# A change to a kernel

A Trainium2 kernel in Tile for eight cores. Each change is traced through the code before it is run; then its result is given, and at the end why.

## The inputs

From the reference program:

~~~python
kernel_name = 'mk_macaron_d1_jaxref_r4_d8c627'
~~~

The reference program's inputs, by name, type and shape, before any split over the cores:

~~~text
L0_attn_resid: bfloat16 [4, 1024, 512]
L0_attn_norm_w: bfloat16 [512]
L0_attn_W_skip: bfloat16 [512, 1024]
L0_attn_W_in: bfloat16 [512, 1024]
L0_attn_conv_w: bfloat16 [4, 1, 1024]
L0_attn_conv_b: bfloat16 [1024]
L0_attn_W_delta_1: bfloat16 [1024, 128]
L0_attn_W_delta_2: bfloat16 [128, 1024]
L0_attn_b_delta_2: bfloat16 [1024]
L0_attn_W_B: bfloat16 [1024, 16]
L0_attn_W_C: bfloat16 [1024, 16]
L0_attn_A_log: bfloat16 [1024, 16]
L0_attn_W_D: bfloat16 [1024]
L0_attn_W_out: bfloat16 [1024, 512]
L0_ffn_W_up: bfloat16 [2048, 512]
L0_ffn_W_gate: bfloat16 [2048, 512]
L0_ffn_W_down: bfloat16 [512, 2048]
~~~

## The kernel

This version passes the check below. Lines that stand in the diff are not repeated here, as marked.

~~~python
import numpy as np
import concourse.bass as bass
from concourse import mybir
bf = mybir.dt.bfloat16
f32 = mybir.dt.float32
A = mybir.AluOpType
AF = mybir.ActivationFunctionType
AX = mybir.AxisListType
RG = [list(range(8))]
AB = ("core_a", "core_b")
ABH = ("core_a", "core_b", "hbm")
# ... lines 12 to 17 stand in the diff
        "L0_attn_W_skip": (None, "hbm"),
        "L0_attn_W_in": (None, "hbm"),
        "L0_attn_conv_w": (None, None, "hbm"),
        "L0_attn_conv_b": ("hbm",),
        "L0_attn_W_delta_1": ("hbm", None),
        "L0_attn_W_delta_2": (None, "hbm"),
        "L0_attn_b_delta_2": ("hbm",),
        "L0_attn_W_B": ("hbm", None),
        "L0_attn_W_C": ("hbm", None),
        "L0_attn_A_log": ("hbm", None),
        "L0_attn_W_D": ("hbm",),
        "L0_attn_W_out": ("hbm", None),
        "L0_ffn_W_up": (ABH, None),
        "L0_ffn_W_gate": (ABH, None),
        "L0_ffn_W_down": (None, ABH),
    }
def kernel(tc, ins, outs):
    nc = tc.nc
    V, G, S, P = nc.vector, nc.gpsimd, nc.scalar, nc.tensor
    out = outs[0]
    sb = tc.sbuf_pool(name="const", bufs=1)
    with (
        tc.sbuf_pool(name="const", bufs=1) as cp,
        tc.sbuf_pool(name="work", bufs=2) as wp,
        tc.sbuf_pool(name="hp", bufs=3) as hp,
        tc.psum_pool(name="ps", bufs=4) as ps,
        tc.psum_pool(name="psb", bufs=3) as psb,
        tc.psum_pool(name="psy", bufs=1) as psy,
    ):
        def allgather(dst, src):
            with tc.collective(replica_groups=RG, shared_outs=[dst], sems=1) as cc:
                inc = cc.remote_dma_broadcast_einops(
                    dst, src, remote_sem=cc.sems[0], repeat="R p f -> S p R f")
                cc.wait_inc(cc.sems[0], inc, acquire=[dst])
        ta = wp.tile([128, 8, 512], bf, name="ta", tag="rv", bufs=2)
        tb = wp.tile([128, 8, 512], bf, name="tb", tag="rv", bufs=2)
        tq1 = wp.tile([128, 2048], bf, name="tq1", tag="dB", bufs=4)
        tq2 = wp.tile([128, 2048], bf, name="tq2", tag="dB", bufs=4)
        wu = ta[:, 0:2, :]
        wg = ta[:, 2:4, :]
        wd = ta[:, 4:6, :].rearrange("p a (b e) -> p (a b) e", e=256)
        junk = ta[:, 6:8, :].rearrange("p a d -> p (a d)")
        nc.sync.dma_start(out=wu, in_=ins["L0_ffn_W_up"].rearrange("(a p) d -> p a d", p=128))
        nc.scalar.dma_start(out=wg, in_=ins["L0_ffn_W_gate"].rearrange("(a p) d -> p a d", p=128))
        nc.sync.dma_start(out=wd, in_=ins["L0_ffn_W_down"].rearrange("(a p) e -> p a e", p=128))
        par_sp = nc.sync.partition_id() % 2
        xs = []
        resid = ins["L0_attn_resid"]
        for c, (st, L) in enumerate(CHUNKS):
            T = L // 2
            xc = cp.tile([128, 512], bf, name=f"x{c}")
            nc.sync.dma_start(
                out=xc[:], in_=resid[0, st:st + L, :].rearrange("(j t) d -> j t d", j=2)[bass.ds(par_sp, 1), :, :].rearrange("j t d -> (j t) d"))
            xs.append(xc)
        par_v = nc.vector.partition_id() % 2
        pb_v = (nc.vector.partition_id() // 2) * 2
        ident = cp.tile([128, 128], bf, name="ident")
        idn = nc.inline_tensor(np.eye(128, dtype=np.float32))
        nc.gpsimd.dma_start(out=ident[:], in_=idn[:])
        ones = cp.tile([128, 128], f32, name="ones")
        G.memset(ones[:], 1.0)
        negh = cp.tile([128, 1], f32, name="negh")
        G.memset(negh[:], -0.5)
        stats = cp.tile([128, 3], f32, name="stats")
        V.tensor_reduce(out=stats[:, 0:1], in_=wu.rearrange("p a d -> p (a d)"), op=A.add, axis=AX.X, apply_absolute_value=True)
        S.activation(junk, wg.rearrange("p a d -> p (a d)"), AF.Abs, accum_out=stats[:, 1:2])
        V.tensor_reduce(out=stats[:, 2:3], in_=wd.rearrange("p a d -> p (a d)"), op=A.add, axis=AX.X, apply_absolute_value=True)
        stall = cp.tile([128, 8, 3], f32, name="stall")
        allgather(stall[:], stats[:])
        raws = []
        for iw, (w, na, nb) in enumerate(((wu, 2, 4), (wg, 2, 4), (wd, 4, 2))):
            pt = ps.tile([128, 1024], bf, name="pt", tag="w")
            for b_ in range(nb):
                for a_ in range(na):
                    k_ = b_ * na + a_ if iw == 2 else a_ * nb + b_
                    P.transpose(pt[:, k_ * 128:(k_ + 1) * 128], w[:, a_, b_ * 128:(b_ + 1) * 128], ident[:])
            raw = tb[:, iw * 2:iw * 2 + 2, :].rearrange("p a d -> p (a d)")
            S.copy(raw, pt[:])
            raws.append(raw)
        pst = ps.tile([128, 24], f32, name="pst", tag="w")
        P.matmul(pst[:], ones[:], stall[:].rearrange("p r k -> p (r k)"), start=True, stop=True)
        tot = cp.tile([128, 3], f32, name="tot")
        V.tensor_reduce(out=tot[:], in_=pst[:].rearrange("p (r k) -> p k r", k=3), op=A.add, axis=AX.X)
        scl = cp.tile([128, 3], f32, name="scl")
        V.tensor_scalar(out=scl[:], in0=tot[:], scalar1=1.0 / (2048 * 512), scalar2=1e-8, op0=A.mult, op1=A.add)
        thr = cp.tile([128, 3], f32, name="thr")
        V.tensor_scalar(out=thr[:], in0=scl[:], scalar1=0.5, scalar2=None, op0=A.mult)
        nthr = cp.tile([128, 3], f32, name="nthr")
        V.tensor_scalar(out=nthr[:], in0=scl[:], scalar1=-0.5, scalar2=None, op0=A.mult)
        fs = cp.tile([128, 1], f32, name="fs")
        V.tensor_scalar(out=fs[:], in0=scl[:, 0:1], scalar1=scl[:, 1:2], scalar2=0.25, op0=A.mult, op1=A.mult)
        V.tensor_scalar(out=fs[:], in0=fs[:], scalar1=scl[:, 2:3], scalar2=None, op0=A.mult)
        q1 = tq1[:]
        q2 = tq2[:, 0:1024]
        wq1 = cp.tile([128, 2, 8, 1024], bf, name="wq1")
        wq2 = cp.tile([128, 8, 1024], bf, name="wq2")
        def quant(dst, src, tmp, k):
            V.tensor_scalar(out=tmp, in0=src, scalar1=nthr[:, k:k + 1], scalar2=None, op0=A.is_lt)
            V.scalar_tensor_tensor(out=dst, in0=src, scalar=thr[:, k:k + 1], in1=tmp, op0=A.is_gt, op1=A.subtract)
        for a_ in range(2):
            for k in range(2):
                quant(q1[:, a_ * 1024 + k * 512:a_ * 1024 + (k + 1) * 512], raws[k][:, a_ * 512:(a_ + 1) * 512],
                      (junk, tq2[:, 1024:2048])[k][:, a_ * 512:(a_ + 1) * 512], k)
            allgather(wq1[:, a_, :, :], q1[:, a_ * 1024:(a_ + 1) * 1024])
        quant(q2, raws[2], tb[:, 6:8, :].rearrange("p a d -> p (a d)"), 2)
        allgather(wq2[:], q2)
        vrow = wp.tile([8, 512], bf, name="vrow", tag="th")
        nc.scalar.dma_start(out=vrow[0:4, :], in_=ins["L0_attn_conv_w"].rearrange("k o e -> k (o e)"))
        nc.scalar.dma_start(out=vrow[4:5, :], in_=ins["L0_attn_conv_b"][:].unsqueeze(0))
        nc.scalar.dma_start(out=vrow[5:6, :], in_=ins["L0_attn_b_delta_2"][:].unsqueeze(0))
        nc.scalar.dma_start(out=vrow[6:7, :], in_=ins["L0_attn_W_D"][:].unsqueeze(0))
        nc.scalar.dma_start(out=vrow[7:8, :], in_=ins["L0_attn_norm_w"][:].unsqueeze(0))
        win = cp.tile([128, 4, 512], bf, name="win")
        wsk = cp.tile([128, 4, 512], bf, name="wsk")
        w1 = cp.tile([128, 4, 128], bf, name="w1")
        w2 = cp.tile([128, 512], bf, name="w2")
        wbc = cp.tile([128, 4, 32], bf, name="wbc")
        alog = cp.tile([128, 4, 16], bf, name="alog")
        wout = cp.tile([128, 4, 512], bf, name="wout")
        cbm = cp.tile([128, 512], bf, name="cbm")
        G.memset(cbm[:], 0.0)
        nc.scalar.dma_start(out=win[:], in_=ins["L0_attn_W_in"].rearrange("(a p) e -> p a e", p=128))
        nc.scalar.dma_start(out=wsk[:], in_=ins["L0_attn_W_skip"].rearrange("(a p) e -> p a e", p=128))
        nc.scalar.dma_start(out=w1[:], in_=ins["L0_attn_W_delta_1"].rearrange("(a p) e -> p a e", p=128))
        nc.scalar.dma_start(out=w2[:], in_=ins["L0_attn_W_delta_2"][:, :])
        nc.scalar.dma_start(out=wbc[:, :, 0:16], in_=ins["L0_attn_W_B"].rearrange("(a p) e -> p a e", p=128))
        nc.scalar.dma_start(out=wbc[:, :, 16:32], in_=ins["L0_attn_W_C"].rearrange("(a p) e -> p a e", p=128))
        nc.scalar.dma_start(out=alog[:], in_=ins["L0_attn_A_log"].rearrange("(a p) e -> p a e", p=128))
        nc.scalar.dma_start(out=wout[:], in_=ins["L0_attn_W_out"].rearrange("(a p) e -> p a e", p=128))
        nc.scalar.dma_start(out=cbm[0:1, :], in_=ins["L0_attn_conv_b"][:].unsqueeze(0))
        pv = ps.tile([128, 4, 8], bf, name="pv", tag="w")
        for a_ in range(4):
            P.transpose(pv[:, a_, :], vrow[:, a_ * 128:(a_ + 1) * 128], ident[0:8, 0:8])
        vt = cp.tile([128, 4, 8], f32, name="vt")
        V.tensor_copy(vt[:], pv[:])
        wD = cp.tile([128, 4], f32, name="wD")
        G.tensor_scalar(out=wD[:], in0=vt[:, :, 6], scalar1=0.5, scalar2=None, op0=A.mult)
        for a_ in range(4):
            G.tensor_scalar(out=win[:, a_, :], in0=win[:, a_, :], scalar1=vt[:, a_, 7:8], scalar2=None, op0=A.mult)
            G.tensor_scalar(out=wsk[:, a_, :], in0=wsk[:, a_, :], scalar1=vt[:, a_, 7:8], scalar2=None, op0=A.mult)
        G.tensor_scalar(out=w1[:], in0=w1[:], scalar1=0.5, scalar2=None, op0=A.mult)
        G.tensor_scalar(out=wbc[:, :, 0:16], in0=wbc[:, :, 0:16], scalar1=0.5, scalar2=None, op0=A.mult)
        G.tensor_scalar(out=wbc[:, :, 16:32], in0=wbc[:, :, 16:32], scalar1=0.25, scalar2=None, op0=A.mult)
        A3 = cp.tile([128, 4, 16], f32, name="A3")
        S.activation(A3[:], alog[:], AF.Exp)
        V.tensor_scalar(out=A3[:], in0=A3[:], scalar1=-1.0, scalar2=None, op0=A.mult)
        dgw = cp.tile([128, 4, 4, 128], bf, name="dgw")
        dgD = cp.tile([128, 4, 128], bf, name="dgD")
        for et in range(NE):
            for k in range(4):
                V.tensor_scalar(out=dgw[:, et, k, :], in0=ident[:], scalar1=vt[:, et, k:k + 1], scalar2=None, op0=A.mult)
            V.tensor_scalar(out=dgD[:, et, :], in0=ident[:], scalar1=wD[:, et:et + 1], scalar2=None, op0=A.mult)
        onesb = cp.tile([128, 256], bf, name="onesb")
        G.memset(onesb[:], 1.0)
        bcp = cp.tile([128, 2, 128], bf, name="bcp")
        G.memset(bcp[:], 0.0)
        NA = 4
        abuf = []
        for i in range(NA):
            at = cp.tile([128, 2, 256], f32, name=f"a{i}")
            G.memset(at[:], 0.0)
            abuf.append(at)
# ... lines 180 to 251 stand in the diff
            else:
                V.tensor_copy(xp[:, :, 0:4], state[c - 1]["xp"][:, :, L:L + 4])
            cs["xp"] = xp
            V.tensor_copy(
                xp[:, :, 4:L + 4].rearrange("p k (j t) -> p j k t", j=2),
                rv[:, bass.ds(pb_v, 2), :].rearrange("p j (k t) -> p j k t", k=4))
            yield
        def stB(c):
            st, L = CHUNKS[c]
            cs = state[c]
            xp = cs["xp"]
# ... lines 263 to 285 stand in the diff
            for et in range(NE):
                P.matmul(p1[:, 0:256], w1[:, et, :], xi[:, et, :], start=(et == 0), stop=(et == 3))
# ... lines 288 to 293 stand in the diff
            for h2 in range(2):
                pk = ps.tile([128, 2, L], f32, name="pk", tag="w")
                for e2 in range(2):
# ... lines 297 to 338 stand in the diff
                if c == 0:
                    for n in range(NS):
                        V.tensor_scalar(out=dB[j][:, n, :], in0=ident[:], scalar1=bcp[:, j, n:n + 1], scalar2=None, op0=A.mult)
                else:
# ... lines 343 to 406 stand in the diff
            yg = cs["yg"]
            rr = []
            for j in range(2):
                s3 = wp.tile([128, 512], bf, name="s3", tag="s3")
# ... lines 411 to 423 stand in the diff
            o = wp.tile([128, 512], bf, name="o", tag="o", bufs=1)
            yield from ffn(x2, o)
            r4 = wp.tile([128, 8, 512], bf, name="r4", tag="rv", bufs=2)
            allgather(r4[:], o[:])
# ... lines 428 to 458 stand in the diff
~~~

## The check

Each version is built for the chip and then run in the instruction-level simulator with its race detector on. The run must end, and the outputs must be finite and agree with the reference within bounds. A version can fail by a data race, a semaphore race, a deadlock, NaN or inf, wrong values, a read of memory that it has not written, or a refusal by the build. The simulator fills memory that was never written with NaN and refuses most reads of bytes that still belong to an earlier tile. Tile gives a tile its slot at its first write; tiles of one tag take their slots in the order in which the code first writes them, while other ready work may be reordered; a deadlock over slots is found when the kernel is built.

## Change 1, to the kernel above

~~~diff
--- before.py
+++ after.py
@@ -12,6 +12,7 @@
 CHUNKS = [(0, 256), (256, 256), (512, 256), (768, 256)]
 NE = 4
 NS = 16
+HID = 1
 def input_shard_spec():
     return {
         "L0_attn_resid": (AB, None, None),
@@ -180,72 +181,81 @@
         hst = cp.tile([128, 4, 16], bf, name="hst")
         sgu = cp.tile([128, 1], f32, name="sgu")
         V.tensor_scalar(out=sgu[:], in0=scl[:, 0:1], scalar1=0.5, scalar2=None, op0=A.mult)
-        def ln_stats(x, tag):
+        def norm(x, xn):
             bs = wp.tile([128, 6], f32, name="bs", tag="bs")
             V.bn_stats(bs[:], x)
             mv = wp.tile([128, 2], f32, name="mv", tag="mv")
             V.bn_aggr(mv[:], bs[:])
-            ve = wp.tile([128, 1], f32, name="ve", tag="ve")
-            G.tensor_scalar(out=ve[:], in0=mv[:, 1:2], scalar1=1e-5, scalar2=None, op0=A.add)
             r = wp.tile([128, 1], f32, name="r", tag="r")
-            G.tensor_tensor(out=r[:], in0=ve[:], in1=negh[:], op=A.pow)
+            V.tensor_scalar(out=r[:], in0=mv[:, 1:2], scalar1=1e-5, scalar2=-0.5, op0=A.add, op1=A.pow)
+            V.tensor_scalar(out=xn, in0=x, scalar1=mv[:, 0:1], scalar2=r[:], op0=A.subtract, op1=A.mult)
             return mv, r
         def transposed(xn, dst):
             pt = ps.tile([128, 4, 128], bf, name="ptx", tag="w")
             for k in range(4):
                 P.transpose(pt[:, k, :], xn[:, k * 128:(k + 1) * 128], ident[:])
+            yield
             S.copy(dst, pt[:].rearrange("p k t -> p (k t)"))
+            yield
         def ffn(x, res):
-            mv, r = ln_stats(x[:], "f")
             xn = wp.tile([128, 512], bf, name="xn", tag="xn")
-            V.tensor_scalar(out=xn[:], in0=x[:], scalar1=mv[:, 0:1], scalar2=r[:], op0=A.subtract, op1=A.mult)
+            norm(x[:], xn[:])
+            yield
             xT = wp.tile([128, 512], bf, name="xT", tag="xT")
-            transposed(xn, xT[:])
-            yield
-            hid = wp.tile([128, 16, 128], bf, name="hid", tag="hid", bufs=1)
-            for g in range(4):
-                pu = ps.tile([128, 512], f32, name="pu", tag="w")
-                pg = ps.tile([128, 512], f32, name="pg", tag="w")
-                for off, pp in ((0, pu), (512, pg)):
-                    for i in range(4):
-                        mt = g * 4 + i
-                        for dk in range(4):
-                            c0 = off + dk * 128
-                            P.matmul(pp[:, i * 128:(i + 1) * 128], wq1[:, mt // 8, mt % 8, c0:c0 + 128], xT[:, dk * 128:(dk + 1) * 128], start=(dk == 0), stop=(dk == 3))
-                th = wp.tile([128, 512], bf, name="th", tag="th")
-                S.activation(th[:], pu[:], AF.Tanh, scale=sgu[:])
+            yield from transposed(xn, xT[:])
+            hid = wp.tile([128, 16, 128], bf, name="hid", tag="hid", bufs=HID)
+            def mm(g, off, pp):
+                for i in range(4):
+                    mt = g * 4 + i
+                    for dk in range(4):
+                        c0 = off + dk * 128
+                        P.matmul(pp[:, i * 128:(i + 1) * 128], wq1[:, mt // 8, mt % 8, c0:c0 + 128], xT[:, dk * 128:(dk + 1) * 128], start=(dk == 0), stop=(dk == 3))
+            def combine(g, th, pu, pg):
                 vv = wp.tile([128, 512], bf, name="vv", tag="vv")
                 V.scalar_tensor_tensor(out=vv[:], in0=th[:], scalar=1.0, in1=pu[:], op0=A.add, op1=A.mult)
                 V.tensor_tensor(out=hid[:, g * 4:(g + 1) * 4, :].rearrange("p m t -> p (m t)"), in0=vv[:], in1=pg[:], op=A.mult)
-                yield
+            prev = None
+            for g in range(4):
+                if prev:
+                    combine(*prev)
+                pu = ps.tile([128, 512], f32, name="pu", tag="w")
+                mm(g, 0, pu)
+                yield
+                th = wp.tile([128, 512], bf, name="th", tag="th")
+                S.activation(th[:], pu[:], AF.Tanh, scale=sgu[:])
+                pg = ps.tile([128, 512], f32, name="pg", tag="w")
+                mm(g, 512, pg)
+                yield
+                prev = (g, th, pu, pg)
+            combine(*prev)
             pd = ps.tile([128, 512], f32, name="pd", tag="w")
             for mt in range(16):
                 P.matmul(pd[:], hid[:, mt, :], wq2[:, mt % 8, (mt // 8) * 512:(mt // 8 + 1) * 512], start=(mt == 0), stop=(mt == 15))
+                if mt % 4 == 3:
+                    yield
             V.scalar_tensor_tensor(out=res[:], in0=pd[:], scalar=fs[:], in1=x[:], op0=A.mult, op1=A.add)
-            yield
         state = {}
         def stA(c):
             st, L = CHUNKS[c]
             cs = state.setdefault(c, {})
             x1 = wp.tile([128, 512], f32, name="x1", tag="x1", bufs=4)
             yield from ffn(xs[c], x1)
-            mv, r1 = ln_stats(x1[:], "m")
-            q_ = wp.tile([128, 1], f32, name="q_", tag="q_")
-            G.tensor_tensor(out=q_[:], in0=r1[:], in1=r1[:], op=A.mult)
-            G.tensor_scalar(out=q_[:], in0=q_[:], scalar1=mv[:, 1:2], scalar2=1e-5, op0=A.mult, op1=A.add)
-            r2 = wp.tile([128, 1], f32, name="r2", tag="r2")
-            G.tensor_tensor(out=r2[:], in0=q_[:], in1=negh[:], op=A.pow)
-            ln = wp.tile([128, 512], bf, name="ln", tag="ln", bufs=1)
-            V.tensor_scalar(out=ln[:], in0=x1[:], scalar1=mv[:, 0:1], scalar2=r1[:], op0=A.subtract, op1=A.mult)
+            ln = wp.tile([128, 512], bf, name="ln", tag="vv")
+            mv, r1 = norm(x1[:], ln[:])
+            q_ = wp.tile([128, 2], f32, name="q_", tag="q_")
+            V.tensor_scalar(out=q_[:, 0:1], in0=mv[:, 1:2], scalar1=r1[:], scalar2=r1[:], op0=A.mult, op1=A.mult)
+            V.tensor_scalar(out=q_[:, 1:2], in0=q_[:, 0:1], scalar1=1e-5, scalar2=-0.5, op0=A.add, op1=A.pow)
             xr = wp.tile([128, 512], bf, name="xr", tag="xn")
-            V.tensor_scalar(out=xr[:], in0=ln[:], scalar1=r2[:], scalar2=None, op0=A.mult)
-            xy = x1
-            G.tensor_tensor(out=xy[:], in0=x1[:], in1=ln[:], op=A.add)
-            cs["xy"] = xy
+            V.tensor_scalar(out=xr[:], in0=ln[:], scalar1=q_[:, 1:2], scalar2=None, op0=A.mult)
+            G.tensor_tensor(out=x1[:], in0=x1[:], in1=ln[:], op=A.add)
+            cs["xy"] = x1
+            yield
             s1 = wp.tile([128, 512], bf, name="s1", tag="s1")
-            transposed(xr, s1[:])
+            yield from transposed(xr, s1[:])
             rv = wp.tile([128, 8, 512], bf, name="rv", tag="rv", bufs=2)
             allgather(rv[:], s1[:])
+            yield
+            yield
             xp = wp.tile([128, 4, L + 4], bf, name="xp", tag="xp")
             if c == 0:
                 V.memset(xp[:, :, 0:4], 0.0)
@@ -263,23 +273,36 @@
             xi = wp.tile([128, 4, L], bf, name="xi", tag="xi")
             sk = wp.tile([128, 4, L], bf, name="sk", tag="sk")
             cs["sk"], cs["xi"] = sk, xi
-            for et in range(NE):
+            def silu2(dst, pp, name):
+                fl = pp[:].rearrange("p a l -> p (a l)")
+                th = wp.tile([128, 512], bf, name=name, tag="th")
+                S.activation(th[:], fl, AF.Tanh, scale=0.5)
+                yield
+                V.scalar_tensor_tensor(out=dst.rearrange("p a l -> p (a l)"), in0=th[:], scalar=1.0, in1=fl, op0=A.add, op1=A.mult)
+            def inproj(et):
                 px = ps.tile([128, L + 4], f32, name="px", tag="w")
                 for dk in range(4):
                     P.matmul(px[:], win[:, dk, et * 128:(et + 1) * 128], xp[:, dk, :], start=(dk == 0), stop=(dk == 3))
-                xe = wp.tile([128, L + 4], bf, name="xe", tag="xe")
-                S.copy(xe[:], px[:])
-                if et % 2 == 0:
-                    pc = ps.tile([128, 2, L], f32, name="pc", tag="w")
+                return px
+            def conv(et, pc, xe):
                 o = pc[:, et % 2, :]
                 P.matmul(o, cbm[:, et * 128:(et + 1) * 128], onesb[:, 0:L], start=True, stop=False)
                 for k in range(4):
                     P.matmul(o, dgw[:, et, k, :], xe[:, k + 1:k + 1 + L], start=False, stop=(k == 3))
+            px, pend, pc = inproj(0), None, None
+            yield
+            for et in range(NE):
+                xe = wp.tile([128, L + 4], bf, name="xe", tag="xe")
+                S.copy(xe[:], px[:])
+                if et + 1 < NE:
+                    px = inproj(et + 1)
+                yield
+                if et % 2 == 0:
+                    pc = ps.tile([128, 2, L], f32, name="pc", tag="w")
+                conv(et, pc, xe)
                 if et % 2 == 1:
-                    th = wp.tile([128, 512], bf, name="thc", tag="th")
-                    fl = pc[:].rearrange("p a l -> p (a l)")
-                    S.activation(th[:], fl, AF.Tanh, scale=0.5)
-                    V.scalar_tensor_tensor(out=xi[:, et - 1:et + 1, :].rearrange("p a l -> p (a l)"), in0=th[:], scalar=1.0, in1=fl, op0=A.add, op1=A.mult)
+                    yield
+                    yield from silu2(xi[:, et - 1:et + 1, :], pc, "thc")
             yield
             s2 = wp.tile([128, 320], bf, name="s2", tag="s2")
             p1 = ps.tile([128, 320], f32, name="p1", tag="w")
@@ -288,6 +311,7 @@
             for j in range(2):
                 for et in range(NE):
                     P.matmul(p1[:, 256 + j * 32:288 + j * 32], xi[:, et, j * 128:(j + 1) * 128], wbc[:, et, :], start=(et == 0), stop=(et == 3))
+            yield
             S.copy(s2[:], p1[:])
             r2v = wp.tile([128, 8, 320], bf, name="r2v", tag="rv", bufs=2)
             allgather(r2v[:], s2[:])
@@ -297,42 +321,24 @@
                     et = h2 * 2 + e2
                     for dk in range(4):
                         P.matmul(pk[:, e2, :], wsk[:, dk, et * 128:(et + 1) * 128], xp[:, dk, 4:], start=(dk == 0), stop=(dk == 3))
-                th = wp.tile([128, 512], bf, name="thk", tag="th")
-                fl = pk[:].rearrange("p a l -> p (a l)")
-                S.activation(th[:], fl, AF.Tanh, scale=0.5)
-                V.scalar_tensor_tensor(out=sk[:, h2 * 2:h2 * 2 + 2, :].rearrange("p a l -> p (a l)"), in0=th[:], scalar=1.0, in1=fl, op0=A.add, op1=A.mult)
-            yield
-            pair = r2v[:, bass.ds(pb_v, 2), :]
+                yield
+                yield from silu2(sk[:, h2 * 2:h2 * 2 + 2, :], pk, "thk")
+            yield
             d1 = wp.tile([128, 256], bf, name="d1", tag="d1")
             V.tensor_tensor(out=d1[:].unsqueeze(1), in0=r2v[:, bass.ds(pb_v, 1), 0:256], in1=r2v[:, bass.ds(pb_v + 1, 1), 0:256], op=A.add)
             V.tensor_tensor(out=bcp[:, :, 0:32].unsqueeze(1), in0=r2v[:, bass.ds(pb_v, 1), 256:320].rearrange("p r (j n) -> p r j n", j=2),
                             in1=r2v[:, bass.ds(pb_v + 1, 1), 256:320].rearrange("p r (j n) -> p r j n", j=2), op=A.add)
-            sa = wp.tile([128, 4, L], f32, name="sa", tag="sa", bufs=1)
-            dl = wp.tile([128, 4, L], f32, name="dl", tag="dl")
+            yield
+            pzs = []
             for h2 in range(2):
                 pz = ps.tile([128, 2, L], f32, name="pz", tag="w")
                 for e2 in range(2):
                     et = h2 * 2 + e2
                     P.matmul(pz[:, e2, :], w2[:, et * 128:(et + 1) * 128], d1[:], start=True, stop=True)
-                for e2 in range(2):
-                    et = h2 * 2 + e2
-                    S.activation(sa[:, et, :], pz[:, e2, :], AF.Abs, bias=vt[:, et, 5:6])
-                    S.activation(dl[:, et, :], pz[:, e2, :], AF.Relu, bias=vt[:, et, 5:6])
-            S.activation(sa[:], sa[:], AF.Exp, scale=-1.0)
-            S.activation(sa[:], sa[:], AF.Ln, bias=1.0)
-            E_ = V if c == 0 else G
-            E_.tensor_tensor(out=dl[:], in0=dl[:], in1=sa[:], op=A.add)
-            u = wp.tile([128, 4, L], bf, name="u", tag="u", bufs=1)
-            E_.tensor_tensor(out=u[:], in0=dl[:], in1=xi[:], op=A.mult)
-            cs["dl"] = dl
-            yield
-            uT = wp.tile([128, 2, 512], bf, name="uT", tag="uT")
-            pt = ps.tile([128, 2, 512], bf, name="ptu", tag="w")
-            for j in range(2):
-                for et in range(NE):
-                    P.transpose(pt[:, j, et * 128:(et + 1) * 128], u[:, et, j * 128:(j + 1) * 128], ident[:])
-            S.copy(uT[:], pt[:])
-            cs["uT"] = uT
+                pzs.append(pz)
+            pct = ps.tile([128, 256], bf, name="pct", tag="w")
+            for j in range(2):
+                P.transpose(pct[:, j * 128:(j + 1) * 128], bcp[:, j, :], ident[:])
             dB = []
             for j in range(2):
                 dB.append(wp.tile([128, 16, 128], bf, name="dB", tag="dB", bufs=4))
@@ -343,64 +349,116 @@
                     G.tensor_tensor(out=dB[j][:], in0=ident[:].unsqueeze(1).broadcast_to([128, NS, 128]),
                                     in1=bcp[:, j, 0:NS].unsqueeze(2).broadcast_to([128, NS, 128]), op=A.mult)
             cs["dB"] = dB
-            pct = ps.tile([128, 256], bf, name="pct", tag="w")
-            for j in range(2):
-                P.transpose(pct[:, j * 128:(j + 1) * 128], bcp[:, j, :], ident[:])
+            yield
             ct = wp.tile([128, 256], bf, name="ct", tag="ct", bufs=1)
             S.copy(ct[:], pct[:])
+            sa = wp.tile([128, 4, L], f32, name="sa", tag="sa", bufs=1)
+            dl = wp.tile([128, 4, L], f32, name="dl", tag="dl")
+            for et in range(NE):
+                pz = pzs[et // 2]
+                S.activation(sa[:, et, :], pz[:, et % 2, :], AF.Abs, bias=vt[:, et, 5:6])
+                S.activation(dl[:, et, :], pz[:, et % 2, :], AF.Relu, bias=vt[:, et, 5:6])
+            yield
+            S.activation(sa[:], sa[:], AF.Exp, scale=-1.0)
+            S.activation(sa[:], sa[:], AF.Ln, bias=1.0)
             cr = []
-            for n2 in range(8):
+            def cmm(n2):
                 if n2 % 4 == 0:
                     cr.append(wp.tile([128, 8, L], bf, name="cr", tag="cr", bufs=4))
                 pr = ps.tile([128, 2, L], f32, name="pr", tag="w")
                 for k in range(2):
                     n = 16 + n2 * 2 + k
                     P.matmul(pr[:, k, :], ident[:, n:n + 1].broadcast_to([128, 128]), ct[:], start=True, stop=True)
+                return n2, pr
+            def cev(n2, pr):
                 S.copy(cr[n2 // 4][:, n2 % 4 * 2:n2 % 4 * 2 + 2, :], pr[:])
-            cs["cr"] = cr
+            pr = cmm(0)
+            yield
+            V.tensor_tensor(out=dl[:], in0=dl[:], in1=sa[:], op=A.add)
+            u = wp.tile([128, 4, L], bf, name="u", tag="u", bufs=1)
+            V.tensor_tensor(out=u[:], in0=dl[:], in1=xi[:], op=A.mult)
+            cs["dl"] = dl
+            cev(*pr)
+            pr = cmm(1)
+            yield
+            uT = wp.tile([128, 2, 512], bf, name="uT", tag="uT")
+            pt = ps.tile([128, 2, 512], bf, name="ptu", tag="w")
+            for j in range(2):
+                for et in range(NE):
+                    P.transpose(pt[:, j, et * 128:(et + 1) * 128], u[:, et, j * 128:(j + 1) * 128], ident[:])
+            cev(*pr)
+            pr = cmm(2)
             if c > 0:
                 e0 = wp.tile([128, 4, 16], f32, name="e0", tag="e0", bufs=1)
-                G.tensor_tensor(out=e0[:], in0=A3[:], in1=dl[:, :, 0:1].broadcast_to([128, 4, 16]), op=A.mult)
-                S.activation(e0[:], e0[:], AF.Exp)
+                V.tensor_tensor(out=e0[:], in0=A3[:], in1=dl[:, :, 0:1].broadcast_to([128, 4, 16]), op=A.mult)
                 cs["e0"] = e0
             yield
-        def scan(c):
-            st, L = CHUNKS[c]
+            S.copy(uT[:], pt[:])
+            cs["uT"] = uT
+            cs["cr"] = cr
+            for n2 in range(3, 8):
+                cev(*pr)
+                pr = cmm(n2)
+                if n2 == 3 and c > 0:
+                    S.activation(e0[:], e0[:], AF.Exp)
+                yield
+            cev(*pr)
+            yield
+        NCH = len(CHUNKS)
+        items = [(c, et, q, s) for c in range(NCH) for et in range(NE) for q in range(4) for s in range(2)]
+        live = {}
+        cur = {}
+        def prep(i):
+            c, et, q, s = items[i]
+            L = CHUNKS[c][1]
             cs = state[c]
-            dl, uT, dB, cr = cs["dl"], cs["uT"], cs["dB"], cs["cr"]
-            yg = wp.tile([128, 4, L], bf, name="yg", tag="yg", bufs=1)
-            ia = 0
-            for et in range(NE):
-                py = psy.tile([128, L], f32, name="py", tag="y")
-                P.matmul(py[:], dgD[:, et, :], cs["xi"][:, et, :], start=True, stop=False)
-                if c > 0:
-                    v0 = wp.tile([128, 16], bf, name="v0", tag="v0")
-                    G.tensor_tensor(out=v0[:], in0=cs["e0"][:, et, :], in1=hst[:, et, :], op=A.mult)
-                for q in range(4):
-                    h = hp.tile([128, 4, L], bf, name="h", tag="h")
-                    for s in range(2):
-                        n0 = q * 4 + s * 2
-                        ub = psb.tile([128, 2, L], f32, name="ub", tag="ub")
-                        for j in range(2):
-                            P.matmul(ub[:, :, j * 128:(j + 1) * 128], uT[:, j, et * 128:(et + 1) * 128], dB[j][:, n0:n0 + 2, :], start=True, stop=(j == 1 or c == 0))
-                            if j == 0 and c > 0:
-                                P.matmul(ub[:, :, 0:1], ident[:], v0[:, n0:n0 + 2].unsqueeze(2), start=False, stop=True)
-                        at = abuf[ia % NA]
-                        ia += 1
-                        for k in range(2):
-                            S.activation(at[:, k, 1:L], dl[:, et, 1:L], AF.Exp, scale=A3[:, et, n0 + k:n0 + k + 1])
-                        V.tensor_tensor_scan(h[:, s * 2:s * 2 + 2, :].rearrange("p n l -> p (n l)"), at[:].rearrange("p n l -> p (n l)"),
-                                             ub[:].rearrange("p n l -> p (n l)"), 0.0, op0=A.mult, op1=A.add)
-                    if c < len(CHUNKS) - 1:
-                        G.tensor_copy(hst[:, et, q * 4:q * 4 + 4].unsqueeze(2), h[:, :, L - 1:L])
-                    hc = hp.tile([128, 4, L], bf, name="hc", tag="hc")
-                    eng = V if q == 3 else G
-                    eng.tensor_tensor(out=hc[:], in0=h[:], in1=cr[q // 2][:, q % 2 * 4:q % 2 * 4 + 4, :], op=A.mult)
-                    for k in range(4):
-                        P.matmul(py[:], ident[:], hc[:, k, :], start=False, stop=(q == 3 and k == 3))
-                    yield
-                V.tensor_tensor(out=yg[:, et, :], in0=py[:], in1=cs["sk"][:, et, :], op=A.mult)
-            cs["yg"] = yg
+            if c > 0 and q == 0 and s == 0:
+                v0 = wp.tile([128, 16], bf, name="v0", tag="v0")
+                V.tensor_tensor(out=v0[:], in0=cs["e0"][:, et, :], in1=hst[:, et, :], op=A.mult)
+                cs["v0"] = v0
+            n0 = q * 4 + s * 2
+            ub = psb.tile([128, 2, L], f32, name="ub", tag="ub")
+            for j in range(2):
+                P.matmul(ub[:, :, j * 128:(j + 1) * 128], cs["uT"][:, j, et * 128:(et + 1) * 128], cs["dB"][j][:, n0:n0 + 2, :], start=True, stop=(j == 1 or c == 0))
+                if j == 0 and c > 0:
+                    P.matmul(ub[:, :, 0:1], ident[:], cs["v0"][:, n0:n0 + 2].unsqueeze(2), start=False, stop=True)
+            at = abuf[i % NA]
+            for k in range(2):
+                S.activation(at[:, k, 1:L], cs["dl"][:, et, 1:L], AF.Exp, scale=A3[:, et, n0 + k:n0 + k + 1])
+            live[i] = (at, ub)
+        def accum(i):
+            c, et, q, s = items[i]
+            cs = state[c]
+            L = CHUNKS[c][1]
+            if q == 0:
+                cs["py"] = psy.tile([128, L], f32, name="py", tag="y")
+                P.matmul(cs["py"][:], dgD[:, et, :], cs["xi"][:, et, :], start=True, stop=False)
+            hc = live.pop(("hc", i))
+            for k in range(4):
+                P.matmul(cs["py"][:], ident[:], hc[:, k, :], start=False, stop=(q == 3 and k == 3))
+        def gate(i):
+            c, et, q, s = items[i]
+            cs = state[c]
+            if et == 0:
+                cs["yg"] = wp.tile([128, 4, CHUNKS[c][1]], bf, name="yg", tag="yg", bufs=2)
+            V.tensor_tensor(out=cs["yg"][:, et, :], in0=cs["py"][:], in1=cs["sk"][:, et, :], op=A.mult)
+        def scan(i):
+            c, et, q, s = items[i]
+            cs = state[c]
+            L = CHUNKS[c][1]
+            at, ub = live.pop(i)
+            if s == 0:
+                cur["h"] = hp.tile([128, 4, L], bf, name="h", tag="h")
+            h = cur["h"]
+            V.tensor_tensor_scan(h[:, s * 2:s * 2 + 2, :].rearrange("p n l -> p (n l)"), at[:].rearrange("p n l -> p (n l)"),
+                                 ub[:].rearrange("p n l -> p (n l)"), 0.0, op0=A.mult, op1=A.add)
+            if s == 1:
+                if c < NCH - 1:
+                    S.copy(hst[:, et, q * 4:q * 4 + 4].unsqueeze(2), h[:, :, L - 1:L])
+                hc = hp.tile([128, 4, L], bf, name="hc", tag="hc")
+                eng = V if q == 3 else G
+                eng.tensor_tensor(out=hc[:], in0=h[:], in1=cs["cr"][q // 2][:, q % 2 * 4:q % 2 * 4 + 4, :], op=A.mult)
+                live[("hc", i)] = hc
         def post(c):
             st, L = CHUNKS[c]
             cs = state[c]
@@ -411,13 +469,16 @@
                 po = ps.tile([128, 512], f32, name="po", tag="w")
                 for et in range(NE):
                     P.matmul(po[:], yg[:, et, j * 128:(j + 1) * 128], wout[:, et, :], start=(et == 0), stop=(et == 3))
+                yield
                 S.activation(s3[:], po[:], AF.Copy, scale=0.5)
                 r3 = wp.tile([128, 8, 512], bf, name="r3", tag="rv", bufs=2)
                 allgather(r3[:], s3[:])
                 rr.append(r3)
             yield
+            yield
+            yield
             x2 = cs["xy"]
-            tz = wp.tile([128, 2, 512], bf, name="tz", tag="tz", bufs=1)
+            tz = wp.tile([128, 2, 512], bf, name="tz", tag="o", bufs=1)
             for j in range(2):
                 V.tensor_tensor(out=tz[:, j:j + 1, :], in0=rr[j][:, bass.ds(pb_v, 1), :], in1=rr[j][:, bass.ds(pb_v + 1, 1), :], op=A.add)
             V.tensor_tensor(out=x2[:].unsqueeze(1), in0=cs["xy"][:].unsqueeze(1), in1=tz[:, bass.ds(par_v, 1), :], op=A.add)
@@ -428,31 +489,41 @@
             for b in range(4):
                 nc.sync.dma_start(out=out[b, st:st + L, :].rearrange("(j t) d -> t j d", j=2), in_=r4[:, 2 * b:2 * b + 2, :])
             yield
-        def drain(g):
-            for _ in g:
-                pass
-        NCH = len(CHUNKS)
-        A_N, B_N, POST_N = 7, 4, 8
-        def chain(*gs):
+        done = object()
+        def run(*gs):
+            gs = list(gs)
+            while gs:
+                gs = [g for g in gs if next(g, done) is not done]
+        def then(*gs):
             for g in gs:
                 yield from g
-        def weave(main, nmain, sides):
-            side, n, acc = chain(*[g for g, _ in sides]), sum(k for _, k in sides), 0.0
-            for _ in main:
-                acc += n / nmain
-                while acc >= 1.0:
-                    acc -= 1.0
-                    next(side, None)
-            drain(side)
-        drain(stA(0))
-        weave(stB(0), B_N, [(stA(1), A_N)])
-        for c in range(NCH):
-            sides = []
-            if c + 1 < NCH:
-                sides.append((stB(c + 1), B_N))
-            if c > 0:
-                sides.append((post(c - 1), POST_N))
-            if c + 2 < NCH:
-                sides.append((stA(c + 2), A_N))
-            weave(scan(c), 15, sides)
-        drain(post(NCH - 1))
+        E = mybir.EngineType
+        with tc.manual_schedule(engines={E.PE, E.Activation, E.DVE}):
+            run(stA(0))
+            run(stB(0), stA(1))
+            prep(0)
+            prep(1)
+            PER = 2 * 4 * NE
+            LAG = 2
+            sideF = then(stA(2), stA(3), *[post(c) for c in range(NCH - 1)])
+            sideB = None
+            for i, (c, et, q, s) in enumerate(items):
+                if i % PER == 0 and c + 1 < NCH:
+                    sideB = stB(c + 1)
+                if i % PER == PER - 2 and i + 2 < len(items):
+                    run(sideB)
+                if i + 2 < len(items):
+                    prep(i + 2)
+                scan(i)
+                k = i - LAG
+                if k >= 0 and items[k][3] == 1:
+                    accum(k)
+                if k >= 1 and items[k - 1][2:] == (3, 1):
+                    gate(k - 1)
+                next(sideB, None)
+                next(sideF, None)
+            n = len(items)
+            accum(n - 1)
+            gate(n - 1)
+            run(sideF)
+            run(post(NCH - 1))
~~~

### Trace

1. Hunks in order.
 - `HID = 1` feeds `bufs=HID` for `hid`, the same count as before.
 - `norm` replaces `ln_stats` and moves the add and pow to `V`. `ffn`, `transposed` and `stA` gain yields. `ln` takes tag "vv", and `q_` becomes [128, 2].
 - In `stB` the in-projection, `silu2`, `pzs`, `pct`, `cmm`/`cev` and `e0` are cut by yields. `e0` keeps tag "e0", `bufs=1`, and its multiply moves from `G` to `V`.
 - `scan` splits into `prep`, `accum`, `gate` and `scan` per item. `v0` moves to `V`, the `hst` copy moves to `S`, and `yg` gets `bufs=2`.
 - `post` gains yields, and `tz` takes tag "o".
 - The driver runs under `tc.manual_schedule(engines={E.PE, E.Activation, E.DVE})`, with `sideB` and `sideF` stepped once per item.

2. Operands. `V.tensor_scalar(... op0=A.add, op1=A.pow)` reads [128, 1] f32 SBUF and adds eps before the -0.5 power. `q_[:, 0:1]` is var·r·r, and then eps and the power follow, so the arithmetic matches the removed lines. The moved `V.tensor_tensor` for `v0` and `e0` reads SBUF only. The `S.copy` into `hst` is SBUF to SBUF. Nothing here puts PSUM on GpSimd.

3. Growth. `yg` adds one 2 KiB slot per partition, while `ln`, `tz`, `ve` and `r2` give space back. There is no net growth. PSUM stays at 4 + 3 + 1 = 8 banks, matching the eight the Trainium skill gives.

4. Tag "w", four slots. Can the weave need a fifth? `stB` holds at most `pz`, `pz`, `pct` at a yield, and `ffn` holds at most `pu`, `pg`. A fifth tile makes PE wait. If `pct` is fifth, it waits for `combine`, whose DVE inputs `pu`, `pg`, `th` all precede it. If `pg` is fifth, it waits for `S.copy(ct[:], pct[:])` or the Abs/Relu reads. The ACT work before those needs only scans whose `ub` went out two items earlier. No cycle closes.

5. Scan items. `abuf[i % 4]` at `prep(i+2)` waits for scan(i-2), already emitted. `ub` has three slots, for items i, i+1 and i+2, and `prep(i+2)` needs scan(i-1), also emitted. For `py` with one slot, gate(7) comes at i=10 and accum(9) at i=11. All of these close.

6. Tag "rv", two slots. `stB` yields: 1 after `inproj(0)`; 2 for et 0; 3, 4, 5 for et 1; 6 for et 2; 7, 8, 9 for et 3; 10 the plain yield; 11 after `p1`; 12 to 15 in the `pk` loop; 16; 17 after `d1`/`bcp`; 18 after `dB`; 19 after Abs/Relu; 20 after `cmm(0)`; 21 after `cmm(1)`; 22 after `e0`.
 For `stB(2)`, call n falls at i = 31 + n, so `r2v` is at i=43 and `d1` at i=48. `stA` yields 21 times, so `post(0)` starts at call 43 of `sideF`, i=42. It puts `r3` at i=43 and i=44, and `tz` at i=47. The second `r3` finds slots held by `r2v` and the first `r3`. Does `tz` before `d1` on DVE lock? The j=0 add needs only the first `r3` and frees it, the second then lands, and the j=1 add follows. No cycle.

7. Tag "e0", one slot. The writer in `stB` is `V.tensor_tensor(out=e0[:], in0=A3[:], ...)` under `if c > 0`. The reader is `V.tensor_tensor(out=v0[:], in0=cs["e0"][:, et, :], ...)`, run in `prep` for q=0, s=0 of every et. Does the next chunk's `e0` come after the last read of this one?
 - Chunk 0: `stB(1)` emits its `e0` at call 22, i=21. No earlier `e0` exists, so it gets the slot.
 - Chunk 1: items 32 to 63. `sideB = stB(2)` is made at i=32 and first called at the end of that iteration. Call 22 falls at i=53, so `e0` of chunk 2 is emitted at the end of iteration 53.
 - Reads of `e0` of chunk 1: items 32, 40, 48 and 56. `prep(56)` runs in iteration 54, since `prep(i + 2)` leads by two. That is the et=3 read, one iteration after the new `e0` write.

8. Consequence. The write of `e0` for chunk 2 needs the only slot, held by `e0` of chunk 1 until the et=3 `v0` has read it. Both instructions are on DVE, and `E.DVE` is in the manual schedule, which fixes that queue to the code's order. The write stands first and waits for a read behind it on the same queue. `run(sideB)` at i=62 is too late to matter. The cycle does not depend on timing. In the old code the `e0` multiply and `v0` were on `G`, which the scheduler placed.

9. Remaining: `yg` in `post`. `post` yields 2 + 3 + 15 + 1 = 21 times. `post(0)` takes calls 43 to 63, so `post(1)` starts at call 64, i=63. `gate(63)` runs when k - 1 = 63, at i=66. The `po` matmul of `post(1)` would then read `yg[:, 3, ...]` before anything wrote it, in the second, fresh `yg` slot. `post(2)` starts at i=84, while `gate(95)` is at i=98, so it is early too. This is a second real fault, but it shows only in a run.

10. Weighing. The `e0` cycle is certain under the fixed DVE order and is a slot deadlock, found at the build before the simulator starts. The early `yg` read would surface as an unwritten read only if the build passed. The forecast is that the build reports a deadlock over the single "e0" slot on the vector queue.

Verdict before the run: it deadlocks (chance of passing: 3 in 100).

### Result

The version deadlocked.

~~~text
concourse.bass_interp.DeadlockException: Deadlock detected!
Tile e0_2432 (needed by I-2433, InstTensorTensor from kernel.py::393) is waiting for a slot of tag 'e0' (without tag= or offset=, a tile's tag is its name) of pool 'work' (bufs=1); all of that tag's slots are held by e0_1565.
If the tiles on a line above must be live at the same time, raise bufs= for their tag or give some of them another tag.
Core 0, ins I-2454, InstTensorTensor from kernel.py::417 deadlocked waiting for instruction I-2433, InstTensorTensor from kernel.py::393 to start in instruction I-2454
Core 0, ins I-2457, InstMatmult from kernel.py::424 deadlocked waiting for instruction I-2454, InstTensorTensor from kernel.py::417 to complete in instruction I-2457
Core 0, ins I-2458, InstMatmult from kernel.py::422 deadlocked waiting for instruction I-2457, InstMatmult from kernel.py::424 to start in instruction I-2458
Core 0, ins I-2462, InstTensorScalarPtr from kernel.py::453 deadlocked waiting for instruction I-2454, InstTensorTensor from kernel.py::417 to start in instruction I-2462
Core 0, ins I-2466, InstMatmult from kernel.py::371 deadlocked waiting for instruction I-2458, InstMatmult from kernel.py::422 to start in instruction I-2466
Core 0, ins I-2467, InstMatmult from kernel.py::371 deadlocked waiting for instruction I-2466, InstMatmult from kernel.py::371 to start in instruction I-2467
Core 0, ins I-2468, InstActivation from kernel.py::403 deadlocked waiting for instruction I-2433, InstTensorTensor from kernel.py::393 to complete in instruction I-2468
Core 0, ins I-2470, InstTensorScalarPtr from kernel.py::215 deadlocked waiting for instruction I-2462, InstTensorScalarPtr from kernel.py::453 to start in instruction I-2470
Core 0, ins I-2471, InstTensorTensor from kernel.py::216 deadlocked waiting for instruction I-2470, InstTensorScalarPtr from kernel.py::215 to complete in instruction I-2471
Core 0, ins I-2473, InstMatmult from kernel.py::212 de
~~~

## Trying a fix

Steps 7 and 8 found it: e0_2432, first written by I-2433 (line 393), needs the slot of e0_1565, whose last `v0` read waits behind it. With one `e0` slot the write must follow `prep(56)`; moving it needs no space. Step 9's early `yg` read is mended too.

~~~diff
--- before.py
+++ after.py
@@ -389,8 +389,4 @@
             cev(*pr)
             pr = cmm(2)
-            if c > 0:
-                e0 = wp.tile([128, 4, 16], f32, name="e0", tag="e0", bufs=1)
-                V.tensor_tensor(out=e0[:], in0=A3[:], in1=dl[:, :, 0:1].broadcast_to([128, 4, 16]), op=A.mult)
-                cs["e0"] = e0
             yield
             S.copy(uT[:], pt[:])
@@ -400,5 +396,9 @@
                 cev(*pr)
                 pr = cmm(n2)
-                if n2 == 3 and c > 0:
+                if n2 == 4 and c > 0:
+                    e0 = wp.tile([128, 4, 16], f32, name="e0", tag="e0", bufs=1)
+                    V.tensor_tensor(out=e0[:], in0=A3[:], in1=dl[:, :, 0:1].broadcast_to([128, 4, 16]), op=A.mult)
+                    cs["e0"] = e0
+                if n2 == 5 and c > 0:
                     S.activation(e0[:], e0[:], AF.Exp)
                 yield
@@ -443,4 +443,5 @@
                 cs["yg"] = wp.tile([128, 4, CHUNKS[c][1]], bf, name="yg", tag="yg", bufs=2)
             V.tensor_tensor(out=cs["yg"][:, et, :], in0=cs["py"][:], in1=cs["sk"][:, et, :], op=A.mult)
+            cs["gated"] = et + 1
         def scan(i):
             c, et, q, s = items[i]
@@ -463,4 +464,6 @@
             st, L = CHUNKS[c]
             cs = state[c]
+            while cs.get("gated", 0) < NE:
+                yield
             yg = cs["yg"]
             rr = []
~~~

Chunk 2's `e0` write moves to call 24, i=55, after the last chunk-1 read at i=54; its Exp at i=56 precedes `prep(64)`. `post(1)` starts at i=66 and `post(2)` at i=98, each after its fourth gate. No tile grows. At i=81 `pg` is a fifth "w" tile, but the `ct` copy can free one. Untested collectives and SBUF room remain the risk. Chance of passing: 77 in 100.

The patched version stopped with an error in the simulator.

~~~text
concourse.bass_interp.WorkerFailure: Worker process crashed during simulation: 2 (exit code 1), 3 (exit code 1), 4 (exit code 1), 5 (exit code 1), 6 (exit code 1), 7 (exit code 1), 8 (exit code 1)
Worker 2 raised NotImplementedError: DVE TensorScalarPtr wait:S[DVE_88]>=4 out=[dt.float32@r_309_set:[[1, 128], [1, 1]]] in=[dt.float32@mv_307_set+1:[[2, 128], [1, 1]], 0.00001, -0.5] op0=AluOpType.add reverse0=False op1=AluOpType.pow reverse1=False apply_transpose=False is_tensor_scalar_addr=False is_scalar_tensor_tensor=False is_tensor_tensor_scan=False negate_second_output=False  update:S[DVE_88]++1 layer=timed_kernel: pow has no VectorE implementation on trn2 (neuron-cc rejects it); use GpSimd
(The other workers' errors are in this exception's `raised`, and on stderr.)
~~~

### A second try, on top of the first

The first try's build got through: the "e0" deadlock is gone, and a fault it hid now shows. Worker 2 stopped at a DVE TensorScalarPtr that writes `r_309` from column 1 of `mv_307` with 0.00001 and -0.5, add then pow. That is `norm`'s `V.tensor_scalar` with `op1=A.pow`, which change 1 put in place of the removed `G.tensor_tensor` against `negh`. The message says pow has no VectorE implementation on trn2 and names GpSimd. Step 2 passed the line for its arithmetic only. `stA` has the same slip in `q_[:, 1:2]`. The other workers' errors are not printed. The repair can put each power on `G`, with the kernel's own `negh` form; the adds can stay on `V`.

~~~diff
--- before.py
+++ after.py
@@ -188,5 +188,6 @@
             V.bn_aggr(mv[:], bs[:])
             r = wp.tile([128, 1], f32, name="r", tag="r")
-            V.tensor_scalar(out=r[:], in0=mv[:, 1:2], scalar1=1e-5, scalar2=-0.5, op0=A.add, op1=A.pow)
+            V.tensor_scalar(out=r[:], in0=mv[:, 1:2], scalar1=1e-5, scalar2=None, op0=A.add)
+            G.tensor_tensor(out=r[:], in0=r[:], in1=negh[:], op=A.pow)
             V.tensor_scalar(out=xn, in0=x, scalar1=mv[:, 0:1], scalar2=r[:], op0=A.subtract, op1=A.mult)
             return mv, r
@@ -245,5 +246,6 @@
             q_ = wp.tile([128, 2], f32, name="q_", tag="q_")
             V.tensor_scalar(out=q_[:, 0:1], in0=mv[:, 1:2], scalar1=r1[:], scalar2=r1[:], op0=A.mult, op1=A.mult)
-            V.tensor_scalar(out=q_[:, 1:2], in0=q_[:, 0:1], scalar1=1e-5, scalar2=-0.5, op0=A.add, op1=A.pow)
+            V.tensor_scalar(out=q_[:, 1:2], in0=q_[:, 0:1], scalar1=1e-5, scalar2=None, op0=A.add)
+            G.tensor_tensor(out=q_[:, 1:2], in0=q_[:, 1:2], in1=negh[:], op=A.pow)
             xr = wp.tile([128, 512], bf, name="xr", tag="xn")
             V.tensor_scalar(out=xr[:], in0=ln[:], scalar1=q_[:, 1:2], scalar2=None, op0=A.mult)
~~~

Both powers return to the engine and form that passed before, on SBUF operands, and no `A.pow` stays on `V`. The in-place power keeps the arithmetic and needs no new tile. DVE now waits for `G` twice; each power needs only earlier DVE work, and `G` is outside the manual schedule, so no cycle is expected. Numerics, races and collectives have still not been seen to run. Chance of passing: 84 in 100.

The patched version passed the check.

The run confirms the three repairs together, none alone and not on a chip. They cure the faults: `e0` keeps one buffer, and `post` waits for four gates. Given up are the power's move to `V`, `e0`'s earlier place and `post`'s earlier start. "DVE now waits for `G` twice" holds for two places, which each chunk reaches four times in all. "For its arithmetic only" is false: step 2 also checked the operand.

## Why change 1 failed

A tile of a `bufs=1` tag can be written only after the last read of the tile before it, and `tc.manual_schedule` keeps DVE in code order, so that read must also stand first in the code. The first message shows both halves. Before the change both multiplies were on `G` outside any manual schedule, so the write could be placed after the reads.

The deadlock hid two more faults. Tile makes a read wait only for writes that stand before it in the code: the `po` matmuls of `post(c)` must stand after all four `gate` multiplies of its chunk, else part of `yg` is unwritten. The removed driver finished `scan(c)` before it wove in `post(c)`.

The other is an engine rule, given by the second message: `A.pow` has no VectorE implementation on trn2. The passing kernel had its powers on `G`, against `negh`.

On a chip. The build stops while the instructions are being ordered, so no program exists and nothing reaches a chip.

The trace in hindsight. The forecast was right. Step 7 decided it: the write at i=53 and the last read at i=54 recount exactly. Step 8 rested on a guess that the manual schedule keeps DVE in code order; the first message settles it. Step 9's early `yg` read recounts as well, but no run showed it: the first build stopped before it, and the patched version holds `post` back with `cs["gated"]`. Step 2 missed a third fault: it checked the operand and the arithmetic of the moved power, but not whether `V` has that operation. The run after the first try stopped on it.

To carry over. When a change fixes an engine's order by hand and interleaves stages, count for each tag whether a tile's first write precedes, on that engine, the last read of the tile whose slot it needs (for `bufs=1`, the tile just before it), and whether each read stands after the writes that it needs. When it moves an operation to another engine, check that this engine has the operation.
